# A change to a kernel

A Trainium2 kernel in raw Bass. Each change is traced through the code before it is run; then its result is given, and at the end why.

## The inputs

The reference program's inputs, by name, type and shape:

~~~text
x: float32 [4, 256, 256]
fside_BxSxS_0: float32 [4, 256, 256]
cond_512: float32 [4, 64]
L0_cond_w: float32 [256]
L0_cond_u: float32 [256]
L0_attn_w_qkv: float32 [256, 8192]
L0_attn_w_z: float32 [256, 4096]
L0_attn_w_b: float32 [256, 32]
L0_attn_w_a: float32 [256, 32]
L0_attn_conv_w: float32 [8192, 4]
L0_attn_dt_bias: float32 [32]
L0_attn_a_log: float32 [32]
L0_attn_norm_w: float32 [128]
L0_attn_w_out: float32 [4096, 256]
L0_cond2_w: float32 [256]
L0_cond2_u: float32 [256]
L0_ffn_gate_w: float32 [64, 256]
L0_ffn_gate_bias: float32 [64]
L0_ffn_w1: float32 [64, 64, 256]
L0_ffn_w2: float32 [64, 256, 64]
L0_ffn_shared_up: float32 [256, 256]
L0_ffn_shared_down: float32 [256, 256]
L1_cond_w: float32 [256]
L1_cond_u: float32 [256]
L1_attn_W_in: float32 [1024, 256]
L1_attn_conv_w: float32 [512, 512]
L1_attn_W_x: float32 [160, 512]
L1_attn_W_dt: float32 [512, 128]
L1_attn_b_dt: float32 [512]
L1_attn_D: float32 [512]
L1_attn_W_out: float32 [256, 512]
L1_cond2_w: float32 [256]
L1_cond2_u: float32 [256]
L1_ffn_w_router: float32 [256, 8]
L1_ffn_w_fc: float32 [8, 256, 256]
L1_ffn_w_proj: float32 [8, 256, 256]
~~~

## The kernel

This version passes the check below. Parts that the changes do not touch are left out, as marked.

~~~python
from collections import Counter
from contextlib import ExitStack
from math import log
import concourse.bass as bass
from concourse import mybir
ALU = mybir.AluOpType
ACT = mybir.ActivationFunctionType
F32 = mybir.dt.float32
BF16 = mybir.dt.bfloat16
AX_X = mybir.AxisListType.X
ds = bass.ds
P = 128
B, T, C = 4, 256, 256
CT = C // P
NT = B * T
TT = NT // P
HALF = 512
NH = NT // HALF
NGATES = 4
NKH, NVH, HD = 16, 32, 128
# ... lines 21 to 23 left out
KS = 4
PAIRS = GV * B
SB = 32
CAP = 30.0
# ... lines 28 to 31 left out
class Chain:
    def __init__(self, eng, sem, base=0):
        self.eng, self.sem, self.base, self.n = eng, sem, base, 0
    def __call__(self, ins):
        self.need(self.issue(ins))
    def issue(self, ins):
        self.n += 1
        ins.then_inc(self.sem, 1)
        return self.n
    def need(self, n):
        self.eng.wait_ge(self.sem, self.base + n)
class Uses:
    def __init__(self, base):
        self.base, self.n = base, Counter()
    def take(self, bank):
        n = self.base(bank) + self.n[bank]
        self.n[bank] += 1
        return n
def halves(h):
# ... lines 51 to 60 stand in the diff
    cond = sb("cond", [P, B, 64])
# ... lines 62 to 162 stand in the diff
    mask32 = sb("mask32", [P, P])
    pre, mag, e, l, sp_, g = (sb(n, [P, TT, NVH]) for n in ("pre", "mag", "e", "l", "soft", "g"))
    g3 = sb("g3", [P, TT, 3, NVH])
    grow = sb("grow", [96, NT])
    hi, mid = sb("hi", [96, NT], BF16), sb("mid", [96, NT], BF16)
    decay_in = sem("decay_in")
    ba_full, beta_read, e_ready, l_ready, ga_ready = (
# ... lines 170 to 184 stand in the diff
            for c in range(CT):
                last = pe.matmul(ba[:, tt, :], rT[:, c, tt * P:(tt + 1) * P], wba[:, c, :],
                                 start=(c == 0), stop=(c == CT - 1))
        last.then_inc(ba_full, 1)
        pe.wait_ge(g3_ready, 1)
        for tt in range(TT):
            last = pe.matmul(banks[1][:, tt * NVH:(tt + 1) * NVH], cum[:, tt % 2, :], g[:, tt, :],
                             start=True, stop=True)
        last.then_inc(cols_full, 1)
        for tt in range(TT):
            last = pe.matmul(banks[2 + tt // 4][0:96, tt % 4 * P:(tt % 4 + 1) * P],
# ... lines 196 to 202 stand in the diff
        act.activation(beta[:], ba[:, :, 0:NVH], ACT.Sigmoid).then_inc(beta_read, 1)
        act.activation(ga[:], alog[:], ACT.Exp).then_inc(ga_ready, 1)
        act.wait_ge(mag_ready, 1)
# ... lines 206 to 240 stand in the diff
def bank_plans():
    return dict(
        q_norm=[6, 7] * GK, k_norm=[6, 7], v_turn=[2, 3, 4, 5] * (GV * NH // 4),
        gram=[2, 3, 0, 1] * (GK * B // 2), decay=[4, 5] * (PAIRS // 2),
        project=[0, 1, 6, 7] * (HF // 4) + [0, 1] * ((NF * NH - HF) // 2), gate=[0, 1, 6, 7] * (GV * NH // 4),
        merge=[2, 3, 4, 5] * 2, solve=[2, 3, 4, 5] * 7,
# ... lines 247 to 253 left out
def delta_phase(nc, ctx, a, env, keep):
    sem, banks, xT, rT, ones, cols = (env[k] for k in ("sem", "banks", "xT", "rT", "ones", "cols"))
    EPS, LNHD = cols[:, 0:1], cols[:, 1:2]
    diag_dram, inv_dram = env["diag_dram"], env["inv_dram"]
    beta, neg_g, rows, eye3, mask, identb = (
        keep[k] for k in ("beta", "neg_g", "rows", "eye3", "mask", "identb"))
    ident = env["ident"]
    def sb(name, shape, dt=F32):
        return ctx.enter_context(nc.sbuf_tensor(name, shape, dt))
# ... lines 263 to 274 left out
    dec = sb("dec", [P, 2, 3 * P])
# ... lines 276 to 284 left out
    bank_full = [sem(f"bank_full{b}") for b in range(8)]
    bank_free = [sem(f"bank_free{b}") for b in range(8)]
    wf_in, wz_in, wo_in, small_in, diag_out, diag_in, inv_out, inv_in = (
        sem(n) for n in ("wf_in", "wz_in", "wo_in", "small_in", "diag_out", "diag_in", "inv_out", "inv_in"))
    conv0_ready, conv_ready, feat_ready, sq_ready, rs_ready, u_ready, dec_ready, act_step = (
        sem(n) for n in ("conv0_ready", "conv_ready", "feat_ready", "sq_ready", "rs_ready", "u_ready",
                         "dec_ready", "gdn_act_step"))
    taps_ready, q_ready, sel_ready, m_ready, inv_ready, og_ready, dve_step = (
        sem(n) for n in ("taps_ready", "q_ready", "sel_ready", "m_ready", "inv_ready",
                         "og_ready", "gdn_dve_step"))
    p64_ready, gated, t64_zero = (sem(n) for n in ("p64_ready", "gated", "t64_zero"))
    pe_passed = sem("pe_passed")
# ... lines 297 to 303 left out
    def sync(sp):
        def load_features(g):
            sp.dma_start(wf[:], a["wf"][ds(g, 1), :, :, :, :].rearrange("o p c f n -> (o p) c f n")).then_inc(wf_in, 16)
# ... lines 307 to 309 left out
        def group(g, first, last):
            sp.wait_ge(sel_ready, g + 1)
            sp.dma_start(wz[:], a["wz"][ds(g, 1), :, :, :, :].rearrange("o p c f n -> (o p) c f n")).then_inc(wz_in, 16)
# ... lines 313 to 330 left out
            sp.dma_start(wo[:], a["wo"][ds(g, 1), :, :, :].rearrange("o p v n -> (o p) v n")).then_inc(wo_in, 16)
        groups(sp, group)
    def tensor(pe):
# ... lines 334 to 345 left out
        def mean(uses, plan, n, slot, squares):
            b = bank(uses, plan, n)
            pe.wait_ge(sq_ready, squares)
            pe.matmul(banks[b][:], ones[:], sq[:, slot, :], start=True, stop=True).then_inc(bank_full[b], 1)
# ... lines 350 to 366 left out
        def group(g, first, last_group):
# ... lines 368 to 412 left out
            for v in range(GV):
                b = bank(uses, "merge", v)
                pe.sem_inc(pe_passed, 1)
# ... lines 416 to 424 left out
            for v in range(GV):
                b = bank(uses, "merge", GV + v)
                pe.sem_inc(pe_passed, 1)
# ... lines 428 to 434 left out
            lo, hi = slice(0, 64), slice(64, 128)
            squares = g * 16 + 8
            for step, (t, part) in enumerate(SOLVE):
                m = (m0, m1)[t]
                for v in range(GV):
                    b = bank(uses, "solve", step * GV + v)
                    pe.sem_inc(pe_passed, 1)
# ... lines 442 to 478 left out
        pe.wait_ge(env["consts_in"], 16)
        pe.wait_ge(env["consts_set"], 3)
        for b in range(8):
            pe.sem_inc(bank_free[b], 1)
# ... lines 483 to 490 left out
    def scalar(act):
        ACT_STEPS = GK * NH + NU
        def own_tap(g, n, uses, first=False):
# ... lines 494 to 499 left out
            act.activation(conv[:, n % 8, :], banks[b][:], ACT.Copy,
                           scale=taps[:, n // NH, KS - 1:KS]).then_inc(conv0_ready, 1)
# ... lines 502 to 513 left out
        def root(uses, plan, n, step):
            b = PLANS[plan][n]
            act.wait_ge(bank_full[b], uses.take(b) + 1)
            scale, bias = (1.0 / HD, 0.0) if plan == "rms" else (1.0, LNHD)
            act.activation(rs[:, n % 3, :], banks[b][:], ACT.Ln, scale=scale, bias=EPS).then_inc(act_step, 1)
            act.wait_ge(act_step, step + n + 1)
            act.sem_inc(bank_free[b], 1)
            act.activation(rs[:, n % 3, :], rs[:, n % 3, :], ACT.Exp, scale=-0.5, bias=bias).then_inc(rs_ready, 1)
# ... lines 522 to 530 left out
        def root_k(uses, kh):
# ... lines 532 to 536 left out
            act.activation(iu[:, kh, :], lk[:, kh, :], ACT.Exp, scale=0.5).then_inc(u_ready, 1)
        def group(g, first, last_group):
# ... lines 539 to 543 left out
            def free_gram(n):
                if n % 2:
                    for b in PLANS["gram"][n - 1:n + 1]:
                        act.sem_inc(bank_free[b], 1)
# ... lines 548 to 636 left out
    def vector(dve):
        def take_taps(g, step):
            step(dve.tensor_copy(taps[:], taps_all[:, ds(g, 1), :, :].rearrange("p o f k -> p (o f) k")))
            dve.sem_inc(taps_ready, 1)
        def tap(g, uses, step, n, k):
# ... lines 642 to 651 left out
            else:
                ins.then_inc(conv_ready, 1)
                dve.wait_ge(conv_ready, g * NF * NH + n + 1)
                dve.sem_inc(bank_free[b], 1)
                uses.take(b)
        def add_output(n, uses):
# ... lines 658 to 660 left out
            dve.tensor_tensor(xT[:, c, halves(h)], xT[:, c, halves(h)], banks[b][:],
                              ALU.add).then_inc(bank_free[b], 1)
        def scale_q(g, n, uses):
# ... lines 664 to 666 left out
            dve.tensor_tensor(q, q, rs[:, n % 3, :], ALU.mult).then_inc(q_ready, 1)
        def group(g, first, last_group):
# ... lines 669 to 678 left out
            dve.sem_inc(sel_ready, 1)
# ... lines 680 to 683 left out
            for n in range(GK * B):
                kh, s = n // B, n % B
                b0, b1 = full("gram", 2 * n), full("gram", 2 * n + 1)
                for r in range(2):
                    uses.take(PLANS["decay"][2 * n + r])
                    dve.wait_ge(dec_ready, g * PAIRS + 2 * n + r + 1)
                    dve.sem_inc(bank_free[PLANS["decay"][2 * n + r]], 1)
# ... lines 691 to 731 left out
            dve.sem_inc(inv_ready, 1)
# ... lines 733 to 735 left out
            for n in range(NU):
                v, h = n // NH, n % NH
                b = full("v_turn", n)
                dve.tensor_tensor(z[:, v, 4 * h:4 * h + 4, :], banks[b][:].rearrange("p (t d) -> p t d", t=4),
                                  iu[:, v // 2, 4 * h:4 * h + 4].unsqueeze(2).to_broadcast([P, 4, HD]),
                                  ALU.mult).then_inc(bank_free[b], 1)
# ... lines 742 to 745 left out
            for k, (t, part) in enumerate(SOLVE):
# ... lines 747 to 749 left out
                for v in range(GV):
                    if part in ("low", "high"):
                        uses.take(PLANS["solve"][k * GV + v])
                    else:
                        b = full("solve", k * GV + v)
                        r = slice(0, 128) if part == "cross" else slice(64, 128)
                        dve.tensor_tensor(z[r, v, t::2, :], z[r, v, t::2, :],
                                          banks[b][r, :].rearrange("p (s d) -> p s d", s=B),
                                          ALU.subtract).then_inc(bank_free[b], 1)
# ... lines 759 to 779 left out
        step = Chain(dve, dve_step)
# ... lines 781 to 792 left out
    def gpsimd(pool):
        pool.memset(t64[:], 0.0).then_inc(t64_zero, 1)
        def group(g):
            for n in range(GV * NH):
                out = zs[:, n // NH, halves(n % NH)]
                pool.wait_ge(og_ready, g * GV * NH + n + 1)
                pool.sem_inc(bank_free[PLANS["mix"][n]], 1)
                pool.tensor_tensor(out, out, rs[:, n % 3, :], ALU.mult).then_inc(gated, 1)
# ... lines 801 to 806 stand in the diff
    E, TOP = ((64, 6), (8, 2))[which]
# ... lines 808 to 820 stand in the diff
    rw = sb("rw", [P, CT, E])
    bias = sb("bias", [P, E])
    sc, sb_ = sb("scores", [P, TT, E]), sb("biased", [P, TT, E])
    pad = 8 - TOP
    masked, marked = sb("masked", [P, TT, E + pad]), sb("marked", [P, TT, E + pad])
    top = sb("top", [P, TT, 8])
    w, total = sb("weights", [P, TT, E]), sb("total", [P, TT])
    wT = sb("weights_t", [E, NT])
    row1 = sb("row1", [1, HALF])
    if which == 0:
# ... lines 831 to 834 left out
    hr, h2, hw = (sb(n, [P, 4, HALF]) for n in ("relu", "relu2", "weighted"))
    gate_in, small_in, chunk_done = (named(n) for n in ("gate_in", "small_in", "chunk_done"))
    chunk_in = [named(f"chunk_in{slot}") for slot in range(2)]
    sig_ready, r_ready, logits_full, scores_ready, sub_ready, exp_ready = (
        named(n) for n in ("sig_ready", "r_ready", "logits_full", "scores_ready", "sub_ready", "exp_ready"))
    w_ready, wT_full, wT_ready, dve_step, row_ready = (
# ... lines 841 to 848 stand in the diff
        def load(c, slot):
            sp.dma_start(chunk[:, slot, :, :],
                         a[pre + "chunks"][ds(c, 1), :, :, :].rearrange("o p k n -> (o p) k n")).then_inc(chunk_in[slot], 16)
            sp.dma_start(spread[:, slot, :],
# ... lines 853 to 858 stand in the diff
                load(k * 2 + slot, slot)
        if NC % 2:
            sp.wait_ge(chunk_done, NC - 2)
            load(NC - 1, 0)
    def gpsimd(pool):
        pool.memset(row1[:], 1.0).then_inc(row_ready, 1)
        def unit(n, slot):
            pool.wait_ge(relu_done, n + 1)
            pool.tensor_tensor(h2[:, slot, :], hr[:, slot, :], hr[:, slot, :], ALU.mult).then_inc(square_done, 1)
        with pool.Fori(0, NC) as k:
            for u in range(4):
                unit(k * 4 + u, u)
    def scalar(act):
        act.activation(sig[:], xT[:], ACT.Sigmoid).then_inc(sig_ready, 1)
        act.wait_ge(logits_full, 1)
        src = banks[0][:, 0:TT * E].rearrange("p (t e) -> p t e", t=TT)
        if which == 0:
            act.activation(sc[:], src, ACT.Sigmoid).then_inc(scores_ready, 1)
        else:
            act.wait_ge(sub_ready, 1)
            act.activation(sc[:], sb_[:], ACT.Exp).then_inc(exp_ready, 1)
# ... lines 880 to 893 stand in the diff
            step(dve.tensor_tensor(sb_[:], sc[:], bias[:].unsqueeze(1).to_broadcast([P, TT, E]), ALU.add))
            for tt in range(TT):
                for g in range(EG):
                    last = dve.max(best2[:, tt, g, :], sb_[:, tt, g * 8:g * 8 + 8])
            step(last)
            dve.memset(gs[:, :, EG:], SENTINEL)
            step(dve.tensor_tensor(gs[:, :, 0:EG], best2[:, :, :, 0], best2[:, :, :, 1], ALU.add))
# ... lines 901 to 937 left out
        if which == 0:
            step(dve.tensor_scalar(total[:], total[:], 1e-20, None, ALU.add))
        step(dve.reciprocal(total[:], total[:]))
        if which == 0:
            step(dve.tensor_scalar(total[:], total[:], RSF, None, ALU.mult))
        dve.tensor_tensor(w[:], w[:], total[:].unsqueeze(2).to_broadcast([P, TT, E]), ALU.mult).then_inc(w_ready, 1)
        dve.wait_ge(wT_full, 1)
        dve.tensor_copy(wT[:, 0:HALF], banks[2][0:E, :])
        dve.tensor_copy(wT[:, HALF:], banks[3][0:E, :]).then_inc(wT_ready, 1)
        def unit(n, slot):
            dve.wait_ge(spread_full, n + 1)
# ... lines 949 to 957 stand in the diff
                dve.tensor_tensor(xT[:, c, halves(h)], xT[:, c, halves(h)], banks[4 + 2 * c + h][:], ALU.add)
    def tensor(pe):
        pe.wait_ge(r_ready, 1)
        pe.wait_ge(small_in, 16 * (2 - which))
        for tt in range(TT):
            for c in range(CT):
                last = pe.matmul(banks[0][:, tt * E:(tt + 1) * E], rT[:, c, tt * P:(tt + 1) * P], rw[:, c, :],
# ... lines 965 to 1001 left out
        with pe.Fori(1, NC // 2) as k:
            turn(k * 2, 0, k)
            turn(k * 2 + 1, 1, k)
        if NC % 2:
            turn(NC - 1, 0, NC // 2, shared=which == 0)
        for u in (2, 3):
            second(NC * 4 - 4 + u, u, (NC - 1) % 2, stop=True)
    return dict(sync=sync, tensor=tensor, scalar=scalar, vector=vector, gpsimd=gpsimd)
def mixer_phase(nc, ctx, a, env):
    sem, banks, xT, rT = (env[k] for k in ("sem", "banks", "xT", "rT"))
# ... lines 1012 to 1027 stand in the diff
        sp.dma_start(D[:], a["mixer_d"]).then_inc(wout_in, 16)
    def tensor(pe):
        def unit(n, w, x, kt, m):
            h = n % NH
            for c in range(kt):
                last = pe.matmul(banks[n % 8][:], w[:, c, m * P:(m + 1) * P], x[:, c, halves(h)],
                                 start=(c == 0), stop=(c == kt - 1))
            last.then_inc(unit_full, 1)
        pe.wait_ge(win_in, 16)
        pe.wait_ge(r_ready, 1)
        for n in range(NU):
            unit(n, win, rT, CT, n // NH)
        for n in range(NU, 2 * NU):
            pe.wait_ge(dve_done, n - 7)
            unit(n, win, rT, CT, n // NH)
        pe.wait_ge(wconv_in, 16)
        for n in range(2 * NU, 3 * NU):
            pe.wait_ge(silu_done, n - 15)
            unit(n, wconv, xs, NI, (n - 2 * NU) // NH)
        pe.wait_ge(wout_in, 32)
        pe.wait_ge(dve_done, 2 * NU)
        for n in range(3 * NU, 3 * NU + CT * NH):
            unit(n, wout, y, NI, (n - 3 * NU) // NH)
    def scalar(act):
        act.activation(sig[:], xT[:], ACT.Sigmoid).then_inc(sig_ready, 1)
        for n in range(NU):
# ... lines 1054 to 1062 stand in the diff
        dve.wait_ge(wout_in, 32)
        dve.wait_ge(silu_done, NU)
        for n in range(NU):
            dve.wait_ge(unit_full, 2 * NU + n + 1)
            m = n // NH
            dve.scalar_tensor_tensor(y[:, m, halves(n % NH)], banks[n % 8][:], D[:, m:m + 1],
                                     zs[:, m, halves(n % NH)], ALU.mult, ALU.mult).then_inc(dve_done, 1)
        for n in range(CT * NH):
            dve.wait_ge(unit_full, 3 * NU + n + 1)
            out = xT[:, n // NH, halves(n % NH)]
            dve.tensor_tensor(out, out, banks[n % 8][:], ALU.add)
    def gpsimd(pool):
        pass
    return dict(sync=sync, tensor=tensor, scalar=scalar, vector=vector, gpsimd=gpsimd)
def layers_kernel(nc, a, out):
    with ExitStack() as ctx:
        def sem(name):
            return ctx.enter_context(nc.semaphore(name))
        def sb(name, shape, dt=F32):
            return ctx.enter_context(nc.sbuf_tensor(name, shape, dt))
        env = dict(sem=sem)
# ... lines 1084 to 1105 stand in the diff
            parts.append(mixer_phase(nc, mem, a, env))
        with ExitStack() as mem:
            parts.append(moe_phase(nc, mem, a, env, 1))
        def run(eng, name):
            for n, part in enumerate(parts):
                part[name](eng)
                eng.drain().then_inc(phase_end, 1)
                eng.wait_ge(phase_end, 5 * (n + 1))
        block = ctx.enter_context(nc.Block())
        @block.sync
        def _(sp):
            run(sp, "sync")
            sp.dma_start(out.rearrange("(c p) n -> p c n", p=P), env["xT"][:]).then_inc(out_done, 16)
# ... lines 1119 to 1131 left out
def laid_out(inputs):
# ... lines 1133 to 1151 left out
    d = {
# ... lines 1153 to 1173 left out
        "ident": np.eye(P, dtype=f4), "eye3": np.tile(np.eye(NVH, dtype=f4), (3, 1)),
# ... lines 1175 to 1192 left out
~~~

## The check

Each version is built for the chip and then run in the instruction-level simulator with its race detector on. The run must end, and the outputs must be finite and agree with the reference within bounds. A version can fail by a data race, a semaphore race, a deadlock, NaN or inf, wrong values, a read of memory that it has not written, or a refusal by the build. The simulator fills memory that was never written with NaN and refuses most reads of bytes that still belong to an earlier tile.

## Change 1, to the kernel above

~~~diff
--- before.py
+++ after.py
@@ -51,10 +51,12 @@
     return slice(h * HALF, (h + 1) * HALF)
 def by_seq(ap, nb=B):
     return ap.rearrange("p (b t) -> p b t", b=nb)
-def gates_phase(nc, ctx, a, env):
+def front_phase(nc, ctx, a, env, keep):
     xT, rT, ident, ones, cols = env["xT"], env["rT"], env["ident"], env["ones"], env["cols"]
     gate_dram, sem = env["gate_dram"], env["sem"]
     consts_in, consts_set = env["consts_in"], env["consts_set"]
+    NG0 = 2
+    NK = NG0 * CT
     def sb(name, shape, dt=F32):
         return ctx.enter_context(nc.sbuf_tensor(name, shape, dt))
     f = sb("side", [P, CT, NT])
@@ -62,101 +64,16 @@
     wu = sb("wu", [P, 2 * NGATES, CT])
     tsum, tf = sb("tsum", [P, B]), sb("tf", [P, B])
     thalf, tout = sb("thalf", [P, B]), sb("tout", [P, B])
-    ew, dw = sb("ew", [P, NGATES, CT]), sb("dw", [P, NGATES, CT])
-    decay = sb("decay", [P, NGATES, CT, B])
+    ew, dw = sb("ew", [P, NG0, CT]), sb("dw", [P, NG0, CT])
+    decay = sb("decay", [P, NG0, CT, B])
     ek, ekv, fm = sb("ek", [P, CT, NT]), sb("ekv", [P, CT, NT]), sb("fm", [P, CT, NT])
     nf, df, nb, db = (sb(n, [P, NT]) for n in ("fwd_num", "fwd_den", "bwd_num", "bwd_den"))
-    uk, euk = sb("uk", [P, 2, NT]), sb("euk", [P, 2, NT])
-    gate = sb("gate", [P, 2, CT, NT])
+    euk, eukv = sb("euk", [P, NK, NT]), sb("eukv", [P, 2, NT])
+    gate = sb("gate", [P, NG0, CT, NT])
     sig = sb("sig", [P, CT, NT])
-    side_in, gate_out = sem("side_in"), [sem(f"gate_out{i}") for i in range(NGATES)]
-    tsum_ready, fm_ready, uk_ready, gate_ready = (
-        sem(n) for n in ("tsum_ready", "fm_ready", "uk_ready", "gate_ready"))
-    tf_ready, ew_ready, dw_ready, ek_ready, euk_ready = (
-        sem(n) for n in ("tf_ready", "ew_ready", "dw_ready", "ek_ready", "euk_ready"))
-    dve_step = sem("gates_dve_step")
-    def sync(sp):
-        sp.dma_start(f[:], a["fT"].rearrange("(c p) n -> p c n", p=P)).then_inc(side_in, 16)
-        sp.dma_start(cond[:], a["cond"].partition_broadcast(P)).then_inc(side_in, 16)
-        sp.dma_start(wu[:], a["wu"]).then_inc(side_in, 16)
-        sp.dma_start(xT[:], a["xT"].rearrange("(c p) n -> p c n", p=P)).then_inc(side_in, 16)
-        sp.dma_start(ident[:], a["ident"]).then_inc(consts_in, 16)
-        for i in range(1, NGATES):
-            sp.wait_ge(gate_ready, i + 1)
-            sp.dma_start(gate_dram[i], gate[:, i % 2, :, :]).then_inc(gate_out[i], 16)
-        for i in range(1, NGATES):
-            sp.wait_ge(gate_out[i], 16)
-    def gpsimd(pool):
-        pool.memset(ones[:], 1.0).then_inc(consts_set, 1)
-        pool.memset(cols[:, 0:1], 1e-6).then_inc(consts_set, 1)
-        pool.memset(cols[:, 1:2], -0.5 * log(HD)).then_inc(consts_set, 1)
-    def scalar(act):
-        act.wait_ge(side_in, 64)
-        act.wait_ge(tsum_ready, 1)
-        act.activation(tf[:], tsum[:], ACT.Sigmoid).then_inc(tf_ready, 1)
-        act.activation(sig[:], xT[:], ACT.Sigmoid)
-        act.activation(ew[:], wu[:, 0:NGATES, :], ACT.Exp).then_inc(ew_ready, 1)
-        act.wait_ge(ew_ready, 1)
-        act.activation(dw[:], ew[:], ACT.Exp, scale=-1.0).then_inc(dw_ready, 1)
-        act.wait_ge(fm_ready, 1)
-        act.activation(ek[:], fm[:], ACT.Exp).then_inc(ek_ready, 1)
-        for k in range(NGATES * CT):
-            act.wait_ge(uk_ready, k + 1)
-            act.activation(euk[:, k % 2, :], uk[:, k % 2, :], ACT.Exp).then_inc(euk_ready, 1)
-    def vector(dve):
-        step = Chain(dve, dve_step)
-        dve.wait_ge(side_in, 64)
-        dve.reduce_sum(tsum[:], cond[:], AX_X).then_inc(tsum_ready, 1)
-        dve.tensor_scalar(fm[:], f[:], CAP, None, ALU.min).then_inc(fm_ready, 1)
-        dve.wait_ge(tf_ready, 1)
-        step(dve.tensor_scalar(tout[:], tf[:], 0.2, 0.8, ALU.mult, ALU.add))
-        step(dve.tensor_scalar(thalf[:], tf[:], 0.5, 0.5, ALU.mult, ALU.add))
-        dve.wait_ge(dw_ready, 1)
-        for i in range(NGATES):
-            for c in range(CT):
-                step(dve.tensor_scalar(decay[:, i, c, :], thalf[:], dw[:, i, c:c + 1], None, ALU.mult))
-        dve.wait_ge(ek_ready, 1)
-        step(dve.tensor_tensor(ekv[:], ek[:], f[:], ALU.mult))
-        for i in range(NGATES):
-            for c in range(CT):
-                k = i * CT + c
-                dve.tensor_scalar(uk[:, k % 2, :], f[:, c, :], wu[:, NGATES + i, c:c + 1], CAP,
-                                  ALU.add, ALU.min).then_inc(uk_ready, 1)
-                for b in range(B):
-                    s = slice(b * T, (b + 1) * T)
-                    dec = decay[:, i, c, b:b + 1].to_broadcast([P, T])
-                    for to, of, way in ((nf, ekv, 1), (df, ek, 1), (nb, ekv, -1), (db, ek, -1)):
-                        last = dve.tensor_tensor_scan(to[:, s][:, ::way], dec, of[:, c, s][:, ::way],
-                                                      0.0, ALU.mult, ALU.add)
-                step(last)
-                step(dve.tensor_tensor(nf[:], nf[:], nb[:], ALU.add))
-                step(dve.tensor_tensor(df[:], df[:], db[:], ALU.add))
-                step(dve.tensor_tensor(nf[:], nf[:], ekv[:, c, :], ALU.subtract))
-                step(dve.tensor_tensor(df[:], df[:], ek[:, c, :], ALU.subtract))
-                dve.wait_ge(euk_ready, k + 1)
-                step(dve.tensor_tensor(nb[:], euk[:, k % 2, :], f[:, c, :], ALU.mult))
-                step(dve.tensor_tensor(df[:], df[:], euk[:, k % 2, :], ALU.add))
-                step(dve.tensor_tensor(nf[:], nf[:], nb[:], ALU.add))
-                step(dve.tensor_scalar(df[:], df[:], 1e-8, None, ALU.max))
-                step(dve.reciprocal(df[:], df[:]))
-                step(dve.tensor_tensor(nf[:], nf[:], df[:], ALU.mult))
-                if i == 3 and c == 0:
-                    dve.wait_ge(gate_out[1], 16)
-                step(dve.tensor_tensor(by_seq(gate[:, i % 2, c, :]), by_seq(nf[:]),
-                                       tout[:].unsqueeze(2).to_broadcast([P, B, T]), ALU.mult))
-            dve.sem_inc(gate_ready, 1)
-            if i == 0:
-                dve.wait_ge(euk_ready, 1)
-                step(dve.tensor_tensor(rT[:], sig[:], gate[:, 0, :, :], ALU.mult))
-    def tensor(pe):
-        pe.wait_ge(consts_in, 16)
-    return dict(sync=sync, tensor=tensor, scalar=scalar, vector=vector, gpsimd=gpsimd)
-def decay_phase(nc, ctx, a, env, keep):
-    sem, banks, rT = env["sem"], env["banks"], env["rT"]
     beta, neg_g, rows, eye3, mask, identb = (
         keep[k] for k in ("beta", "neg_g", "rows", "eye3", "mask", "identb"))
-    def sb(name, shape, dt=F32):
-        return ctx.enter_context(nc.sbuf_tensor(name, shape, dt))
+    banks = env["banks"]
     wba = sb("wba", [P, CT, 2 * NVH])
     dtb, alog, ga = sb("dtb", [P, NVH]), sb("alog", [P, NVH]), sb("ga", [P, NVH])
     cum = sb("cum", [P, 2, P])
@@ -170,15 +87,14 @@
         sem(n) for n in ("ba_full", "beta_read", "e_ready", "l_ready", "ga_ready"))
     mag_ready, g3_ready, cols_full, rows_full = (
         sem(n) for n in ("mag_ready", "g3_ready", "cols_full", "rows_full"))
-    dve_step = sem("decay_dve_step")
-    def sync(sp):
+    def load_decay(sp):
         sp.dma_start(wba[:], a["wba"].rearrange("(c p) n -> p c n", p=P)).then_inc(decay_in, 16)
         sp.dma_start(dtb[:], a["dt_bias"].partition_broadcast(P)).then_inc(decay_in, 16)
         sp.dma_start(alog[:], a["a_log"].partition_broadcast(P)).then_inc(decay_in, 16)
         sp.dma_start(cum[:], a["cum"]).then_inc(decay_in, 16)
         sp.dma_start(mask32[:], a["mask"]).then_inc(decay_in, 16)
         sp.dma_start(eye3[:], a["eye3"]).then_inc(decay_in, 16)
-    def tensor(pe):
+    def decay_tensor(pe):
         pe.wait_ge(decay_in, 96)
         ba = banks[0][:].rearrange("p (t n) -> p t n", t=TT)
         for tt in range(TT):
@@ -196,7 +112,7 @@
                              g3[:, tt, :, :].rearrange("p a h -> p (a h)"), cum[:, tt % 2, :],
                              start=True, stop=True)
         last.then_inc(rows_full, 1)
-    def scalar(act):
+    def decay_scalar(act):
         act.wait_ge(decay_in, 96)
         act.wait_ge(ba_full, 1)
         ba = banks[0][:].rearrange("p (t n) -> p t n", t=TT)
@@ -206,35 +122,139 @@
         act.activation(e[:], mag[:], ACT.Exp, scale=-1.0).then_inc(e_ready, 1)
         act.wait_ge(e_ready, 1)
         act.activation(l[:], e[:], ACT.Ln, bias=1.0).then_inc(l_ready, 1)
+    def decay_vector(dve, step):
+        def early():
+            dve.wait_ge(decay_in, 96)
+            dve.tensor_copy(mask[:], mask32[:])
+            dve.tensor_copy(identb[:], env["ident"][:])
+            dve.wait_ge(beta_read, 1)
+            ba = banks[0][:].rearrange("p (t n) -> p t n", t=TT)
+            step(dve.tensor_tensor(pre[:], ba[:, :, NVH:], dtb[:].unsqueeze(1).to_broadcast([P, TT, NVH]), ALU.add))
+            dve.scalar_tensor_tensor(mag[:], pre[:], -1.0, pre[:], ALU.mult, ALU.max).then_inc(mag_ready, 1)
+        def middle():
+            dve.wait_ge(l_ready, 1)
+            step(dve.scalar_tensor_tensor(sp_[:], pre[:], 0.0, l[:], ALU.max, ALU.add))
+            dve.wait_ge(ga_ready, 1)
+            step(dve.scalar_tensor_tensor(g[:], sp_[:], -1.0, ga[:].unsqueeze(1).to_broadcast([P, TT, NVH]),
+                                          ALU.mult, ALU.mult))
+            dve.tensor_copy(g3[:], g[:].unsqueeze(2).to_broadcast([P, TT, 3, NVH])).then_inc(g3_ready, 1)
+        def late():
+            dve.wait_ge(cols_full, 1)
+            dve.tensor_scalar(neg_g[:], banks[1][:, 0:TT * NVH].rearrange("p (t n) -> p t n", t=TT), -1.0, None, ALU.mult)
+            dve.wait_ge(rows_full, 1)
+            dve.tensor_copy(grow[:, 0:HALF], banks[2][0:96, :])
+            step(dve.tensor_copy(grow[:, HALF:], banks[3][0:96, :]))
+            step(dve.tensor_copy(hi[:], grow[:]))
+            step(dve.tensor_tensor(grow[:], grow[:], hi[:], ALU.subtract))
+            step(dve.tensor_copy(mid[:], grow[:]))
+            step(dve.tensor_tensor(grow[:], grow[:], mid[:], ALU.subtract))
+            dve.tensor_copy(rows[0:32, :], hi[0:32, :])
+            dve.tensor_copy(rows[32:64, :], mid[32:64, :])
+            step(dve.tensor_copy(rows[64:96, :], grow[64:96, :]))
+        return early, middle, late
+    side_in, gate_out, gate_ready = (sem(n) for n in ("side_in", "gate_out", "gate_ready"))
+    tsum_ready, fm_ready, uk_ready, own_ready, own_used = (
+        sem(n) for n in ("tsum_ready", "fm_ready", "uk_ready", "own_ready", "own_used"))
+    tf_ready, dw_ready, ew_ready, ek_ready, euk_ready, r_ready = (
+        sem(n) for n in ("tf_ready", "dw_ready", "ew_ready", "ek_ready", "euk_ready", "r_ready"))
+    dve_step, pool_step = sem("front_dve_step"), sem("front_pool_step")
+    def sync(sp):
+        sp.dma_start(f[:], a["fT"].rearrange("(c p) n -> p c n", p=P)).then_inc(side_in, 16)
+        sp.dma_start(cond[:], a["cond"].partition_broadcast(P)).then_inc(side_in, 16)
+        sp.dma_start(wu[:], a["wu"]).then_inc(side_in, 16)
+        sp.dma_start(xT[:], a["xT"].rearrange("(c p) n -> p c n", p=P)).then_inc(side_in, 16)
+        sp.dma_start(ident[:], a["ident"]).then_inc(consts_in, 16)
+        load_decay(sp)
+        sp.wait_ge(gate_ready, 1)
+        sp.dma_start(gate_dram[:, :, :], gate[:, 1, :, :]).then_inc(gate_out, 16)
+        sp.wait_ge(gate_out, 16)
+    def gpsimd(pool):
+        pool.memset(ones[:], 1.0).then_inc(consts_set, 1)
+        pool.memset(cols[:, 0:1], 1e-6).then_inc(consts_set, 1)
+        pool.memset(cols[:, 1:2], -0.5 * log(HD)).then_inc(consts_set, 1)
+        pool.wait_ge(side_in, 64)
+        for k in range(NK):
+            i, c = k // CT, k % CT
+            pool.tensor_scalar(euk[:, k, :], f[:, c, :], wu[:, NGATES + i, c:c + 1], CAP,
+                               ALU.add, ALU.min).then_inc(uk_ready, 1)
+        pool.wait_ge(ek_ready, 1)
+        for k in range(NK):
+            own = euk[:, k, :]
+            pool.wait_ge(euk_ready, k + 1)
+            pool.tensor_tensor(own, own, ek[:, k % CT, :], ALU.subtract).then_inc(pool_step, 1)
+            pool.wait_ge(pool_step, k + 1)
+            if k >= 2:
+                pool.wait_ge(own_used, k - 1)
+            pool.tensor_tensor(eukv[:, k % 2, :], own, f[:, k % CT, :], ALU.mult).then_inc(own_ready, 1)
+    def scalar(act):
+        act.wait_ge(side_in, 64)
+        act.wait_ge(fm_ready, 1)
+        act.activation(ek[:], fm[:], ACT.Exp).then_inc(ek_ready, 1)
+        act.activation(ew[:], wu[:, 0:NG0, :], ACT.Exp).then_inc(ew_ready, 1)
+        act.wait_ge(ew_ready, 1)
+        act.activation(dw[:], ew[:], ACT.Exp, scale=-1.0).then_inc(dw_ready, 1)
+        for k in range(NK):
+            act.wait_ge(uk_ready, k + 1)
+            act.activation(euk[:, k, :], euk[:, k, :], ACT.Exp).then_inc(euk_ready, 1)
+            if k == 0:
+                act.wait_ge(tsum_ready, 1)
+                act.activation(tf[:], tsum[:], ACT.Sigmoid)
+                act.activation(sig[:], xT[:], ACT.Sigmoid).then_inc(tf_ready, 1)
+        decay_scalar(act)
     def vector(dve):
         step = Chain(dve, dve_step)
-        dve.wait_ge(decay_in, 96)
-        dve.tensor_copy(mask[:], mask32[:])
-        dve.tensor_copy(identb[:], env["ident"][:])
-        dve.wait_ge(beta_read, 1)
-        ba = banks[0][:].rearrange("p (t n) -> p t n", t=TT)
-        step(dve.tensor_tensor(pre[:], ba[:, :, NVH:], dtb[:].unsqueeze(1).to_broadcast([P, TT, NVH]), ALU.add))
-        dve.scalar_tensor_tensor(mag[:], pre[:], -1.0, pre[:], ALU.mult, ALU.max).then_inc(mag_ready, 1)
-        dve.wait_ge(l_ready, 1)
-        step(dve.scalar_tensor_tensor(sp_[:], pre[:], 0.0, l[:], ALU.max, ALU.add))
-        dve.wait_ge(ga_ready, 1)
-        step(dve.scalar_tensor_tensor(g[:], sp_[:], -1.0, ga[:].unsqueeze(1).to_broadcast([P, TT, NVH]),
-                                      ALU.mult, ALU.mult))
-        dve.tensor_copy(g3[:], g[:].unsqueeze(2).to_broadcast([P, TT, 3, NVH])).then_inc(g3_ready, 1)
-        dve.wait_ge(cols_full, 1)
-        dve.tensor_scalar(neg_g[:], banks[1][:, 0:TT * NVH].rearrange("p (t n) -> p t n", t=TT), -1.0, None, ALU.mult)
-        dve.wait_ge(rows_full, 1)
-        dve.tensor_copy(grow[:, 0:HALF], banks[2][0:96, :])
-        step(dve.tensor_copy(grow[:, HALF:], banks[3][0:96, :]))
-        step(dve.tensor_copy(hi[:], grow[:]))
-        step(dve.tensor_tensor(grow[:], grow[:], hi[:], ALU.subtract))
-        step(dve.tensor_copy(mid[:], grow[:]))
-        step(dve.tensor_tensor(grow[:], grow[:], mid[:], ALU.subtract))
-        dve.tensor_copy(rows[0:32, :], hi[0:32, :])
-        dve.tensor_copy(rows[32:64, :], mid[32:64, :])
-        step(dve.tensor_copy(rows[64:96, :], grow[64:96, :]))
-    def gpsimd(pool):
-        pass
+        dve.wait_ge(side_in, 64)
+        dve.tensor_scalar(fm[:], f[:], CAP, None, ALU.min).then_inc(fm_ready, 1)
+        dve.reduce_sum(tsum[:], cond[:], AX_X).then_inc(tsum_ready, 1)
+        dve.wait_ge(ek_ready, 1)
+        step(dve.tensor_tensor(ekv[:], ek[:], f[:], ALU.mult))
+        dve.wait_ge(dw_ready, 1)
+        dve.wait_ge(tf_ready, 1)
+        step(dve.tensor_scalar(tout[:], tf[:], 0.2, 0.8, ALU.mult, ALU.add))
+        step(dve.tensor_scalar(thalf[:], tf[:], 0.5, 0.5, ALU.mult, ALU.add))
+        for i in range(NG0):
+            for c in range(CT):
+                step(dve.tensor_scalar(decay[:, i, c, :], thalf[:], dw[:, i, c:c + 1], None, ALU.mult))
+        def scans(k):
+            i, c = k // CT, k % CT
+            for b in range(B):
+                s = slice(b * T, (b + 1) * T)
+                dec = decay[:, i, c, b:b + 1].to_broadcast([P, T])
+                for to, of, way in ((nf, ekv, 1), (df, ek, 1), (nb, ekv, -1), (db, ek, -1)):
+                    last = dve.tensor_tensor_scan(to[:, s][:, ::way], dec, of[:, c, s][:, ::way],
+                                                  0.0, ALU.mult, ALU.add)
+            step(last)
+        def combine(k):
+            i, c = k // CT, k % CT
+            dve.tensor_tensor(nf[:], nf[:], nb[:], ALU.add)
+            step(dve.tensor_tensor(df[:], df[:], db[:], ALU.add))
+            dve.wait_ge(own_ready, k + 1)
+            step(dve.tensor_tensor(df[:], df[:], euk[:, k, :], ALU.add))
+            step(dve.tensor_scalar(df[:], df[:], 1e-8, None, ALU.max))
+            dve.tensor_tensor(nf[:], nf[:], eukv[:, k % 2, :], ALU.add).then_inc(own_used, 1)
+            step(dve.reciprocal(df[:], df[:]))
+            for b in range(B):
+                s = slice(b * T, (b + 1) * T)
+                last = dve.scalar_tensor_tensor(gate[:, i, c, s], nf[:, s], tout[:, b:b + 1], df[:, s],
+                                                ALU.mult, ALU.mult)
+            step(last)
+        for k in range(CT):
+            scans(k)
+            combine(k)
+        dve.tensor_tensor(rT[:], sig[:], gate[:, 0, :, :], ALU.mult).then_inc(r_ready, 1)
+        early, middle, late = decay_vector(dve, step)
+        scans(2)
+        early()
+        combine(2)
+        middle()
+        scans(3)
+        combine(3)
+        dve.sem_inc(gate_ready, 1)
+        late()
+    def tensor(pe):
+        pe.wait_ge(consts_in, 16)
+        pe.wait_ge(r_ready, 1)
+        decay_tensor(pe)
     return dict(sync=sync, tensor=tensor, scalar=scalar, vector=vector, gpsimd=gpsimd)
 HF = 2 * GK * NH
 NU = GV * NH
@@ -801,6 +821,91 @@
         with pool.Fori(0, NG) as g:
             group(g)
     return dict(sync=sync, tensor=tensor, scalar=scalar, vector=vector, gpsimd=gpsimd)
+def late_gates(nc, ctx, a, env, named):
+    def sb(n, shape, dt=F32):
+        return ctx.enter_context(nc.sbuf_tensor("late_" + n, shape, dt))
+    G = 2
+    gates = env["gates"][:].rearrange("p g c (b t) -> p g (c b) t", b=B)
+    side = sb("side", [P, CT, NT])
+    slices = side[:].rearrange("p c (b t) -> p (c b) t", b=B)
+    wu, cond = sb("wu", [P, 2 * NGATES, CT]), sb("cond", [P, B, 64])
+    tsum, tf, tout, thalf = (sb(n, [P, B]) for n in ("tsum", "tf", "tout", "thalf"))
+    ew, dw = sb("ew", [P, G, CT]), sb("dw", [P, G, CT])
+    factors, now = sb("factors", [P, CT, B, 2 * G + 1]), sb("now", [P, 2 * G + 1])
+    f = sb("slice", [P, T])
+    ex = sb("exps", [P, 1 + G, T])
+    ekv, own, ownv = sb("ekv", [P, T]), sb("own", [P, G, T]), sb("ownv", [P, G, T])
+    nf, df, nb, db = (sb(n, [P, G, T]) for n in ("fwd_num", "fwd_den", "bwd_num", "bwd_den"))
+    side_in, tsum_ready, tf_ready, ew_ready, dw_ready, ex_ready, exp_done, step_done = (
+        named("late_" + n) for n in ("side_in", "tsum_ready", "tf_ready", "ew_ready", "dw_ready", "ex_ready",
+                                     "exp_done", "dve_step"))
+    BEFORE_SLICES, SLICE_STEPS = 2, 13
+    def sync(sp):
+        sp.dma_start(side[:], a["fT"].rearrange("(c p) n -> p c n", p=P)).then_inc(side_in, 16)
+        sp.dma_start(cond[:], a["cond"].partition_broadcast(P)).then_inc(side_in, 16)
+        sp.dma_start(wu[:], a["wu"]).then_inc(side_in, 16)
+    def scalar(act):
+        act.wait_ge(side_in, 48)
+        act.wait_ge(tsum_ready, 1)
+        act.activation(tf[:], tsum[:], ACT.Sigmoid).then_inc(tf_ready, 1)
+        act.activation(ew[:], wu[:, G:2 * G, :], ACT.Exp).then_inc(ew_ready, 1)
+        act.wait_ge(ew_ready, 1)
+        act.activation(dw[:], ew[:], ACT.Exp, scale=-1.0).then_inc(dw_ready, 1)
+    def exp(act, k):
+        act.wait_ge(ex_ready, k + 1)
+        act.activation(ex[:], ex[:], ACT.Exp).then_inc(exp_done, 1)
+    def total(dve):
+        dve.wait_ge(side_in, 48)
+        dve.reduce_sum(tsum[:], cond[:], AX_X).then_inc(tsum_ready, 1)
+    def vector(dve):
+        step = Chain(dve, step_done)
+        dve.wait_ge(tf_ready, 1)
+        dve.wait_ge(dw_ready, 1)
+        dve.tensor_scalar(tout[:], tf[:], 0.2, 0.8, ALU.mult, ALU.add)
+        step(dve.tensor_scalar(thalf[:], tf[:], 0.5, 0.5, ALU.mult, ALU.add))
+        for c in range(CT):
+            for g in range(G):
+                dve.tensor_scalar(factors[:, c, :, g], thalf[:], dw[:, g, c:c + 1], None, ALU.mult)
+                dve.tensor_copy(factors[:, c, :, G + g], wu[:, NGATES + G + g, c:c + 1].to_broadcast([P, B]))
+            last = dve.tensor_copy(factors[:, c, :, 2 * G], tout[:])
+        step(last)
+        assert step.n == BEFORE_SLICES
+    def part(dve, k, u):
+        step = Chain(dve, step_done, BEFORE_SLICES + k * SLICE_STEPS)
+        step.n = (0, 2, 2, 4, 5, 6, 10, 11)[u]
+        if u == 0:
+            dve.tensor_copy(now[:], factors[:].rearrange("p c b n -> p (c b) n")[:, ds(k, 1), :]
+                            .rearrange("p o n -> p (o n)"))
+            step(dve.tensor_copy(f[:], slices[:, ds(k, 1), :].rearrange("p o t -> p (o t)")))
+            for g in range(G):
+                dve.tensor_scalar(ex[:, 1 + g, :], f[:], now[:, G + g:G + g + 1], CAP, ALU.add, ALU.min)
+            step(dve.tensor_scalar(ex[:, 0, :], f[:], CAP, None, ALU.min))
+            dve.sem_inc(ex_ready, 1)
+        elif u == 2:
+            dve.wait_ge(exp_done, k + 1)
+            step(dve.tensor_tensor(ekv[:], ex[:, 0, :], f[:], ALU.mult))
+            step(dve.tensor_tensor(own[:], ex[:, 1:, :], ex[:, 0:1, :].to_broadcast([P, G, T]), ALU.subtract))
+        elif u in (3, 4):
+            to_num, to_den, way = ((nf, df, 1), (nb, db, -1))[u - 3]
+            for g in range(G):
+                dec = now[:, g:g + 1].to_broadcast([P, T])
+                for to, of in ((to_num, ekv[:]), (to_den, ex[:, 0, :])):
+                    last = dve.tensor_tensor_scan(to[:, g, ::way], dec, of[:, ::way], 0.0, ALU.mult, ALU.add)
+            step(last)
+        elif u == 5:
+            dve.tensor_tensor(ownv[:], own[:], f[:].unsqueeze(1).to_broadcast([P, G, T]), ALU.mult)
+            dve.tensor_tensor(nf[:], nf[:], nb[:], ALU.add)
+            step(dve.tensor_tensor(df[:], df[:], db[:], ALU.add))
+            step(dve.tensor_tensor(df[:], df[:], own[:], ALU.add))
+            step(dve.tensor_scalar(df[:], df[:], 1e-8, None, ALU.max))
+            step(dve.tensor_tensor(nf[:], nf[:], ownv[:], ALU.add))
+        elif u == 6:
+            step(dve.reciprocal(df[:], df[:]))
+        elif u == 7:
+            step(dve.scalar_tensor_tensor(nf[:], nf[:], now[:, 2 * G:2 * G + 1], df[:], ALU.mult, ALU.mult))
+            step(dve.tensor_copy(gates[:, :, ds(k, 1), :].rearrange("p g o t -> p g (o t)"), nf[:]))
+            assert step.n == SLICE_STEPS
+    return dict(sync=sync, scalar=scalar, exp=exp, total=total, vector=vector, part=part)
 def moe_phase(nc, ctx, a, env, which):
     sem, banks, xT, rT, ones, ident = (env[k] for k in ("sem", "banks", "xT", "rT", "ones", "ident"))
     name = f"ffn{which}_"
@@ -808,13 +913,13 @@
     NM = 32 if which == 0 else 16
     NS = 2 if which == 0 else 0
     EG, TOPG = 8, 4
-    gate_no = 1 if which == 0 else 3
     pre = f"L{which}_"
     def sb(n, shape, dt=F32):
         return ctx.enter_context(nc.sbuf_tensor(name + n, shape, dt))
     def named(n):
         return sem(name + n)
-    gate, sig = sb("gate", [P, CT, NT]), sb("sig", [P, CT, NT])
+    gate = sb("gate", [P, CT, NT])[:] if which == 0 else env["gates"][:, 1, :, :]
+    sig = sb("sig", [P, CT, NT])
     NC = (NM + NS) // 2
     chunk = sb("chunk", [P, 2, 4, 2 * P])
     spread = sb("spread", [E, 2, 2 * P])
@@ -841,8 +946,10 @@
         named(n) for n in ("w_ready", "wT_full", "wT_ready", "dve_step", "row_ready"))
     hidden_full, relu_done, square_done, spread_full, hidden_done, acc_full = (
         named(n) for n in ("hidden_full", "relu_done", "square_done", "spread_full", "hidden_done", "acc_full"))
+    late = late_gates(nc, ctx, a, env, named) if which == 0 else None
     def sync(sp):
-        sp.dma_start(gate[:], env["gate_dram"][gate_no]).then_inc(gate_in, 16)
+        if which == 0:
+            sp.dma_start(gate, env["gate_dram"]).then_inc(gate_in, 16)
         sp.dma_start(rw[:], a[pre + "router"].rearrange("(c p) e -> p c e", p=P)).then_inc(small_in, 16)
         if which == 0:
             sp.dma_start(bias[:], a["gate_bias"].partition_broadcast(P)).then_inc(small_in, 16)
@@ -853,6 +960,8 @@
                          a[pre + "spread"][ds(c, 1), :, :].rearrange("o e n -> (o e) n")).then_inc(chunk_in[slot], 16)
         load(0, 0)
         load(1, 1)
+        if late:
+            late["sync"](sp)
         with sp.Fori(1, NC // 2) as k:
             for slot in range(2):
                 sp.wait_ge(chunk_done, k * 2 + slot - 1)
@@ -880,14 +989,23 @@
         def unit(n, slot):
             act.wait_ge(hidden_full, n + 1)
             act.activation(hr[:, slot, :], banks[slot % 2][:], ACT.Relu).then_inc(relu_done, 1)
-        with act.Fori(0, NC) as k:
-            for u in range(4):
-                unit(k * 4 + u, u)
+        if late:
+            late["scalar"](act)
+        with act.Fori(0, NC // 2) as k:
+            for u in range(8):
+                unit(k * 8 + u, u % 4)
+                if late and u == 1:
+                    late["exp"](act, k)
+        for u in range(NC % 2 * 4):
+            unit(NC // 2 * 8 + u, u)
     def vector(dve):
         step = Chain(dve, dve_step)
-        dve.wait_ge(gate_in, 16)
+        if which == 0:
+            dve.wait_ge(gate_in, 16)
         dve.wait_ge(sig_ready, 1)
-        dve.tensor_tensor(rT[:], sig[:], gate[:], ALU.mult).then_inc(r_ready, 1)
+        dve.tensor_tensor(rT[:], sig[:], gate, ALU.mult).then_inc(r_ready, 1)
+        if late:
+            late["total"](dve)
         dve.wait_ge(small_in, 16 * (2 - which))
         if which == 0:
             dve.wait_ge(scores_ready, 1)
@@ -949,9 +1067,15 @@
             dve.wait_ge(square_done, n + 1)
             dve.tensor_tensor(hw[:, slot, :], h2[:, slot, :], banks[2 + slot % 2][:], ALU.mult)\
                .then_inc(hidden_done, 1)
-        with dve.Fori(0, NC) as k:
-            for u in range(4):
-                unit(k * 4 + u, u)
+        if late:
+            late["vector"](dve)
+        with dve.Fori(0, NC // 2) as k:
+            for u in range(8):
+                unit(k * 8 + u, u % 4)
+                if late:
+                    late["part"](dve, k, u)
+        for u in range(NC % 2 * 4):
+            unit(NC // 2 * 8 + u, u)
         dve.wait_ge(acc_full, 1)
         for c in range(CT):
             for h in range(NH):
@@ -1012,16 +1136,15 @@
     NI = 4
     def sb(n, shape, dt=F32):
         return ctx.enter_context(nc.sbuf_tensor("mixer_" + n, shape, dt))
-    gate, sig = sb("gate", [P, CT, NT]), sb("sig", [P, CT, NT])
+    gate, sig = env["gates"][:, 0, :, :], sb("sig", [P, CT, NT])
     win, wconv, wout = sb("win", [P, CT, 2 * NI * P]), sb("wconv", [P, NI, NI * P]), sb("wout", [P, NI, C])
     D = sb("d", [P, NI])
     xs, zs, y = (sb(n, [P, NI, NT]) for n in ("x", "z", "y"))
-    gate_in, win_in, wconv_in, wout_in, sig_ready, r_ready = (
-        sem("mixer_" + n) for n in ("gate_in", "win_in", "wconv_in", "wout_in", "sig_ready", "r_ready"))
+    win_in, wconv_in, wout_in, sig_ready, r_ready = (
+        sem("mixer_" + n) for n in ("win_in", "wconv_in", "wout_in", "sig_ready", "r_ready"))
     unit_full, silu_done, dve_done = (sem("mixer_" + n) for n in ("unit_full", "silu_done", "dve_done"))
     NU = NI * NH
     def sync(sp):
-        sp.dma_start(gate[:], env["gate_dram"][2]).then_inc(gate_in, 16)
         sp.dma_start(win[:], a["mixer_in"].rearrange("(c p) e -> p c e", p=P)).then_inc(win_in, 16)
         sp.dma_start(wconv[:], a["mixer_conv"].rearrange("(c p) e -> p c e", p=P)).then_inc(wconv_in, 16)
         sp.dma_start(wout[:], a["mixer_out"].rearrange("(c p) e -> p c e", p=P)).then_inc(wout_in, 16)
@@ -1054,9 +1177,8 @@
             act.wait_ge(unit_full, NU + n + 1)
             act.activation(zs[:, n // NH, halves(n % NH)], banks[n % 8][:], ACT.Silu).then_inc(silu_done, 1)
     def vector(dve):
-        dve.wait_ge(gate_in, 16)
         dve.wait_ge(sig_ready, 1)
-        dve.tensor_tensor(rT[:], sig[:], gate[:], ALU.mult).then_inc(r_ready, 1)
+        dve.tensor_tensor(rT[:], sig[:], gate, ALU.mult).then_inc(r_ready, 1)
         for n in range(NU):
             dve.wait_ge(unit_full, n + 1)
             dve.tensor_copy(xs[:, n // NH, halves(n % NH)], banks[n % 8][:]).then_inc(dve_done, 1)
@@ -1084,22 +1206,21 @@
         env["banks"] = [ctx.enter_context(nc.psum_tensor(f"bank{i}", [P, 512], F32)) for i in range(8)]
         env["xT"], env["rT"] = sb("xT", [P, CT, NT]), sb("rT", [P, CT, NT])
         env["ident"], env["ones"], env["cols"] = sb("ident", [P, P]), sb("ones", [P, P]), sb("cols", [P, 2])
-        env["gate_dram"] = nc.dram_tensor("gate_dram", (NGATES, P, CT, NT), F32).ap()
+        env["gate_dram"] = nc.dram_tensor("gate_dram", (P, CT, NT), F32).ap()
         env["diag_dram"] = nc.dram_tensor("diag_dram", (4, PAIRS, 2, SB, SB), F32).ap()
         env["inv_dram"] = nc.dram_tensor("inv_dram", (4, PAIRS, 2, SB, SB), F32).ap()
         env["consts_in"], env["consts_set"] = sem("consts_in"), sem("consts_set")
         phase_end, out_done = sem("phase_end"), sem("out_done")
         parts = []
-        with ExitStack() as mem:
-            parts.append(gates_phase(nc, mem, a, env))
         with ExitStack() as kept:
             keep = {n: kept.enter_context(nc.sbuf_tensor(n, shape, dt)) for n, shape, dt in (
                 ("beta", [P, TT, NVH], F32), ("neg_g", [P, TT, NVH], F32), ("rows", [96, NT], BF16),
                 ("eye3", [96, NVH], F32), ("mask", [P, P], BF16), ("identb", [P, P], BF16))}
             with ExitStack() as mem:
-                parts.append(decay_phase(nc, mem, a, env, keep))
+                parts.append(front_phase(nc, mem, a, env, keep))
             with ExitStack() as mem:
                 parts.append(delta_phase(nc, mem, a, env, keep))
+        env["gates"] = sb("gates", [P, 2, CT, NT])
         with ExitStack() as mem:
             parts.append(moe_phase(nc, mem, a, env, 0))
         with ExitStack() as mem:
~~~

### Trace

1. The diff, hunk by hunk.
 - `gates_phase` and `decay_phase` merge into `front_phase`; two gates instead of four. `euk` is [P,4,NT], `eukv` [P,2,NT], `gate` [P,2,CT,NT].
 - Decay loads become `load_decay`, and its engine code becomes `decay_tensor`, `decay_scalar`, and `early`/`middle`/`late`.
 - New front bodies use `uk_ready`, `own_ready`, `own_used`, `pool_step`, `tf_ready`, `r_ready`, `gate_ready`, `gate_out`.
 - `late_gates` is added: gates 2 and 3 by slices, with `late_` buffers and 8 semaphores.
 - `moe_phase`: `gate` is a DRAM load for which 0, else `env["gates"][:, 1]`; ACT and DVE loops run 8 units per trip.
 - `mixer_phase`: its gate comes from `env["gates"][:, 0]`, and `gate_in` is gone.
 - `layers_kernel`: `gate_dram` is one gate, one phase fewer, and `gates` is allocated after `kept` closes.

2. Front scalar and vector start. DVE waits `side_in` 64 (four loads: f, cond, wu, xT) and writes `fm`. ACT waits `fm_ready`, writes `ek`, then `ew`, waits `ew_ready`, writes `dw`. In trip k=0 it waits `tsum_ready`, writes `tf` and then `sig`, whose increment is `tf_ready`. ScalarE is strict FIFO, so `tf` is finished too. DVE waits `ek_ready`, `dw_ready`, `tf_ready` before its readers. Closed.

3. Does `euk` get touched by three engines without order? Pool writes the clipped sum at k and increments `uk_ready`; ACT waits k+1, exponentiates in place and increments `euk_ready`; Pool waits k+1, subtracts `ek`, and waits `pool_step` k+1 before the multiply. DVE waits `own_ready` k+1. For `eukv`, k=2 waits `own_used` 1 (combine(0) read slot 0) and k=3 waits 2. Ordered for all four trips.

4. Arithmetic of the own term. Forward plus backward scans count `ek` of the current element twice. The kernel adds `euk - ek`, leaving one `ek` plus `euk`, equal to the former subtract and add. The same holds for the numerator. In `combine`, the unstepped `nf` add is covered by the following stepped `df` add, and the later `nf` add by the stepped reciprocal. Values agree.

5. Cross-engine cycle in front? DVE `early` waits `beta_read`; that comes from ACT after its four exponentials, which need only `uk_ready` and `tsum_ready`, both issued earlier. `ba_full` needs PE, which needs `r_ready`, incremented before `early`. ACT then waits `mag_ready` (end of `early`), and `middle` waits `l_ready`. PE waits `g3_ready` from `middle`, and `late` waits `cols_full`, `rows_full`. No cycle.

6. Removed phase boundary: which waits went with it? The old gates phase had PE execute `pe.wait_ge(consts_in, 16)`, then every engine met at `phase_end`, so `ident` had landed before `decay_phase` ran `dve.tensor_copy(identb[:], env["ident"][:])`. In the new code that copy is in `early()` of the same phase that loads `ident` with `sp.dma_start(ident[:], a["ident"]).then_inc(consts_in, 16)`.

7. Is the copy ordered after that DMA? DVE waits ahead of it are: `side_in` 64, `ek_ready`, `dw_ready`, `tf_ready`, `own_ready` 1 and 2, its own steps, and `decay_in` 96. None of these is `consts_in`. The senders are ACT (waited `side_in`, `fm_ready`, `ew_ready`, `uk_ready`, `tsum_ready`) and Pool (waited `side_in`, `ek_ready`, `euk_ready`, `own_used` and its own steps); neither waited `consts_in`. Only PE waits `consts_in` 16. The first signal of PE reaching DVE is `ba_full` through ACT's `beta_read`, and `dve.wait_ge(beta_read, 1)` stands on the line after the `identb` copy. So the PE chain arrives too late.

8. Could `decay_in` 96 serve as the order? Its six loads are issued on sp after the `ident` load. The Trainium skill's page "DMA: Bandwidth & Descriptors" says completion is not FIFO per issuing engine, and that the ordering an author has is the DMA's own completion semaphore. A strongly ordered increment covers earlier writes from its own SDMA engine, which in practice may cover `ident` when a later load uses the same 16 engines; that is an accident of shapes rather than a semaphore edge. By waits, the DMA write of `ident` and the DVE read are unordered.

9. Memory. Front: side 8, ek/ekv/fm 24, four rows 16, euk 16, eukv 8, gate 16, sig 8, decay buffers about 20, kept and global about 22 KiB; far below 208 KiB. MoE 0 adds 26 KiB of late buffers and stays near 115 KiB. Semaphores grow by about seven. No refusal.

10. `late_gates` counts. `vector` makes 2 steps, equal to `BEFORE_SLICES`. `part`: u=0 gives 1,2; u=2 gives 3,4; u=3 5; u=4 6; u=5 7 to 10; u=6 11; u=7 12,13. The starting tuple (0,2,2,4,5,6,10,11) matches. k=0 has base 2, k=3 base 41, k=7 base 93 and last value 106. NC is 17, so the loop has 8 trips, matching 8 slices of (c b). Indices hold.

11. `ex` handover: DVE waits its step for the last write, then increments `ex_ready`; ACT waits k+1 after unit 1, and DVE waits `exp_done` k+1 at u=2. DVE unit 0 precedes `ex_ready` and needs nothing from ACT's exp, so there is no cycle. At k+1 the rewrite of `ex` and `now` follows stepped readers. Unit numbers: 8 trips of 8 plus 64..67 make 68 = 17*4; for which 1, 4 trips of 8 make 32. Slots are u % 4 as before.

12. `gates` is written by the last slice at k=7 under a step wait and read by mixer and MoE 1 after `phase_end`. `gate_dram` is written after `gate_ready`, and sp waits `gate_out` 16 before the boundary. Closed.

13. Weighing. The late slices, loops and handovers hold. The `identb` copy lacks any wait path from `consts_in`, on every schedule, though in time the DMA has very likely landed, so values would stay right. The forecast is a race report between the `ident` load and the DVE read in `early`.

Verdict before the run: it fails with a data race (chance of passing: 13 in 100).

### Result

The version passed the check.

## Why change 1 passed

A near version deadlocked:

~~~text
DeadlockException: Deadlock detected!
simulate(): machine quiescent with 12 timeline(s) still parked — deadlock:
  The program has branches, so an instruction said to be still to come may never run.
  Core 0: ACT is stuck at I-3021 (EventSemaphore, just before kernel.py:192): side_in (Sem114) is 64 and must be >= 80. Everything found on this core that adds to it has run; SP I-55 (DMACopy, kernel.py:165) is the last in program order.
  Core 0: DVE is stuck at I-4397 (TensorScalarPtr, kernel.py:207): side_in (Sem114) is 64 and must be >= 80. Everything found on this core that adds to it has run; SP I-55 (DMACopy, kernel.py:165) is the last in program order.
[cut]
~~~

From that version to this one:

~~~diff
--- before.py
+++ after.py
@@ -173,5 +173,5 @@
         pool.memset(cols[:, 0:1], 1e-6).then_inc(consts_set, 1)
         pool.memset(cols[:, 1:2], -0.5 * log(HD)).then_inc(consts_set, 1)
-        pool.wait_ge(side_in, 80)
+        pool.wait_ge(side_in, 64)
         for k in range(NK):
             i, c = k // CT, k % CT
@@ -188,5 +188,5 @@
             pool.tensor_tensor(eukv[:, k % 2, :], own, f[:, k % CT, :], ALU.mult).then_inc(own_ready, 1)
     def scalar(act):
-        act.wait_ge(side_in, 80)
+        act.wait_ge(side_in, 64)
         act.wait_ge(fm_ready, 1)
         act.activation(ek[:], fm[:], ACT.Exp).then_inc(ek_ready, 1)
@@ -204,5 +204,5 @@
     def vector(dve):
         step = Chain(dve, dve_step)
-        dve.wait_ge(side_in, 80)
+        dve.wait_ge(side_in, 64)
         dve.tensor_scalar(fm[:], f[:], CAP, None, ALU.min).then_inc(fm_ready, 1)
         dve.reduce_sum(tsum[:], cond[:], AX_X).then_inc(tsum_ready, 1)
@@ -840,5 +840,5 @@
         named("late_" + n) for n in ("side_in", "tsum_ready", "tf_ready", "ew_ready", "dw_ready", "ex_ready",
                                      "exp_done", "dve_step"))
-    BEFORE_SLICES, SLICE_STEPS = 1, 13
+    BEFORE_SLICES, SLICE_STEPS = 2, 13
     def sync(sp):
         sp.dma_start(side[:], a["fT"].rearrange("(c p) n -> p c n", p=P)).then_inc(side_in, 16)
@@ -864,10 +864,11 @@
         dve.tensor_scalar(tout[:], tf[:], 0.2, 0.8, ALU.mult, ALU.add)
         step(dve.tensor_scalar(thalf[:], tf[:], 0.5, 0.5, ALU.mult, ALU.add))
-        assert step.n == BEFORE_SLICES
         for c in range(CT):
             for g in range(G):
                 dve.tensor_scalar(factors[:, c, :, g], thalf[:], dw[:, g, c:c + 1], None, ALU.mult)
                 dve.tensor_copy(factors[:, c, :, G + g], wu[:, NGATES + G + g, c:c + 1].to_broadcast([P, B]))
-            dve.tensor_copy(factors[:, c, :, 2 * G], tout[:])
+            last = dve.tensor_copy(factors[:, c, :, 2 * G], tout[:])
+        step(last)
+        assert step.n == BEFORE_SLICES
     def part(dve, k, u):
         step = Chain(dve, step_done, BEFORE_SLICES + k * SLICE_STEPS)
~~~

The easiest place to break is `dve.tensor_copy(identb[:], env["ident"][:])` in `early()`. The old phase boundary followed PE's `consts_in` wait; now no wait on `consts_in` reaches DVE before the copy, and the last wait above it is `dve.wait_ge(decay_in, 96)`. SP issues the `ident` load first, then six `decay_in` loads, and 96 needs all of their increments. By the DMA skill page, an increment lands only after every earlier write from its SDMA engine, across queues. The `mask32` and `cum` loads span 128 partitions, so k = 16: each engine's increment follows its share of `ident`. That the simulator accepts the copy by this rule is likely; no run isolates it.

The near version shows what the 64s prevent. Only `f`, `cond`, `wu` and `xT` add to `side_in`: 4 × 16 = 64. `ident` adds to `consts_in`. With 80, the message reports ACT and DVE stuck at "64 and must be >= 80". Pool had the same wait, but the shown part of the message does not name it.

That version also lacked `step(last)` after the `factors` writes, with `BEFORE_SLICES` at 1. Its run shows nothing about that, since it deadlocked earlier. Here `step(last)` orders them before `part` copies `factors` into `now`, and step 2 matches the constant.

On a chip. No chip run of this version is shown, and a pass in the simulator leaves that open.

The trace in hindsight. Step 8 went wrong. It noted that a strongly ordered increment "may cover `ident`", then dismissed this as "an accident of shapes rather than a semaphore edge". It assumed that only a wait on `consts_in` could order the copy. The shapes are printed: `ident` and `mask32` are [P, P] and `cum` is [P, 2, P], so the k rule gives 16. SP issues `ident` before `load_decay(sp)`, and DVE waits for the full 96. The page's warning that completion is not FIFO concerns a later DMA on fewer engines than the earlier one; here the later ones use all 16. Step 7 is correct that no `consts_in` wait reaches DVE, but step 13 made that decisive. Steps 2 and 10 did close the places where the near version differs: four loads for `side_in` 64, and two steps for `BEFORE_SLICES`. Step 9's "near 115 KiB" for MoE 0 is too low: the printed buffers alone come to about 125 KiB, still far below 208 KiB. The other recounted figures hold.

To carry over. When merged phases drop a wait on a DMA, check whether a later DMA from the same issuing engine, spread over all 16 SDMA engines, is waited for in full before calling the read unordered. Recount each semaphore threshold from the loads that add to it.
